# Start-value offset for the buffer-free semaphores: the Count and Ring classes, their waits, and a setup step on the Pool engine

A Trainium2 kernel in raw Bass, reviewed for correctness before it was run.

## The reference

~~~python
import numpy as np
import jax
import jax.numpy as jnp
def _softmax(x, axis=-1):
    return jax.nn.softmax(x, axis=axis)
def _gelu(x):
    return jax.nn.gelu(x, approximate=True)
def _silu(x):
    return jax.nn.silu(x)
def _sigmoid(x):
    return jax.nn.sigmoid(x)
def _layernorm(x, axis=-1, eps=1e-05):
    m = jnp.mean(x, axis=axis, keepdims=True)
    v = jnp.var(x, axis=axis, keepdims=True)
    return (x - m) / jnp.sqrt(v + eps)
def _scatter_add(tgt, idx, src, axis=0):
    return tgt.at[idx].add(src)
def _segment_sum(src, seg, n):
    return jax.ops.segment_sum(src, seg, n)
kernel_name = 'mk_decoder_postln_d1_seqx_r4_a68001'
def setup_inputs(seed: int=0):
    np.random.seed(seed)
    _w = jnp.asarray
    def _rec_inputs():
        import jax
        import jax.numpy as jnp
        _rk = jax.random.key(seed)
        x = -0.0002928 + 1 * jax.random.normal(jax.random.fold_in(_rk, 1), (16, 256, 256), jnp.float32)
        _lenS = 256 - jax.random.randint(jax.random.fold_in(_rk, 7), (16,), 0, max(1, 256 // 4) + 1, jnp.int32)
        _lenS2 = 256 - jax.random.randint(jax.random.fold_in(_rk, 8), (16,), 0, max(1, 256 // 4) + 1, jnp.int32)
        _ctx_1024P = jax.random.normal(jax.random.fold_in(_rk, 11), (16, 16, 256), jnp.float32)
        _ctx_1024c = jax.random.dirichlet(jax.random.fold_in(_rk, 511), 0.3 * jnp.ones((16,), jnp.float32), (16, 256))
        _ctx_1024t = jnp.einsum('bsk,bkd->bsd', _ctx_1024c, _ctx_1024P)
        _ctx_1024t = _ctx_1024t * jax.lax.rsqrt(jnp.mean(jnp.square(_ctx_1024t)) + 1e-12) * 0.953939
        ctx_1024 = -1.39393e-06 + 0.999914 * (_ctx_1024t + 0.3 * jax.random.normal(jax.random.fold_in(_rk, 611), (16, 256, 256), jnp.float32))
        _validS = jnp.arange(256)[None, :] < _lenS[:, None]
        _validS2 = jnp.arange(256)[None, :] < _lenS2[:, None]
        _causal = jnp.tril(jnp.ones((256, 256), dtype=bool))
        mask_BxS2_if1 = jnp.where(jnp.ones((16, 256), dtype=bool), 1, 0).astype(jnp.int32)
        return (x, ctx_1024, mask_BxS2_if1)
    x, ctx_1024, mask_BxS2_if1 = _rec_inputs()
    def _L0_attn_setup():
        import jax, jax.numpy as jnp
        import numpy as np
        D = 256
        D_FFN = 512
        CHUNK = 64
        def rms_norm(x, g, eps=1e-06):
            norm = jax.lax.rsqrt(jnp.mean(x * x, axis=-1, keepdims=True) + eps)
            return x * norm * g
        def bit_linear(x, w):
            x_scale = jnp.clip(jnp.max(jnp.abs(x), axis=-1, keepdims=True), 1e-05, None)
            x_q = jnp.clip(jnp.round(x / x_scale * 127.0), -128, 127)
            w_mean = jnp.mean(w)
            w_c = w - w_mean
            w_scale = jnp.clip(jnp.mean(jnp.abs(w_c)), 1e-05, None)
            w_q = jnp.clip(jnp.round(w_c / w_scale), -1, 1)
            y = jnp.einsum('bsi,oi->bso', x_q, w_q) * (w_scale * x_scale / 127.0)
            return y
        def chunked_scan(decay, value, chunk_size=CHUNK):
            b, s, d = decay.shape
            pad = (chunk_size - s % chunk_size) % chunk_size
            if pad > 0:
                decay = jnp.pad(decay, ((0, 0), (0, pad), (0, 0)), constant_values=1.0)
                value = jnp.pad(value, ((0, 0), (0, pad), (0, 0)), constant_values=0.0)
            n = (s + pad) // chunk_size
            dc = decay.reshape(b, n, chunk_size, d)
            vc = value.reshape(b, n, chunk_size, d)
            log_dc = jnp.log(jnp.clip(dc, 1e-10, None))
            cum_decay = jnp.exp(jnp.cumsum(log_dc, axis=2))
            weighted = vc / jnp.clip(cum_decay, 1e-10, None)
            intra = cum_decay * jnp.cumsum(weighted, axis=2)
            cd_t = jnp.moveaxis(cum_decay, 1, 0)
            in_t = jnp.moveaxis(intra, 1, 0)
            def step(state, inputs):
                cd_c, intra_c = inputs
                chunk_states = intra_c + cd_c * state[:, None, :]
                return (chunk_states[:, -1], chunk_states)
            init = jnp.zeros((b, d), dtype=decay.dtype)
            _, states = jax.lax.scan(step, init, (cd_t, in_t))
            states = jnp.moveaxis(states, 0, 1).reshape(b, n * chunk_size, d)
            return states[:, :s]
        def make_decay_bias(d):
            q = d // 4
            return jnp.concatenate([jnp.full((q,), -2.2, jnp.float32), jnp.zeros((2 * q,), jnp.float32), jnp.full((d - 3 * q,), 4.6, jnp.float32)])
        key = jax.random.key(seed)
        ks = jax.random.split(key, 7)
        b, s = (4, 1024)
        return {'x': jax.random.normal(ks[0], (b, s, D), jnp.float32), 'w_gate': jax.random.normal(ks[1], (D_FFN, D), jnp.float32) * 0.02, 'w_down': jax.random.normal(ks[2], (D, D_FFN), jnp.float32) * 0.02, 'w_a': jax.random.normal(ks[3], (D, D), jnp.float32) * 0.02, 'w_i': jax.random.normal(ks[4], (D, D), jnp.float32) * 0.02, 'w_v': jax.random.normal(ks[5], (D, D), jnp.float32) * 0.02, 'decay_bias': make_decay_bias(D), 'g_pre': jnp.ones((D,), jnp.float32), 'g_post': jnp.ones((D,), jnp.float32)}
    _L0_attn_all = _L0_attn_setup()
    _L0_attn_in = {k: v for k, v in _L0_attn_all.items() if k in ('w_gate', 'w_down', 'w_a', 'w_i', 'w_v', 'decay_bias', 'g_pre', 'g_post')}
    del _L0_attn_all
    def _L0_xattn_setup():
        import jax, jax.numpy as jnp
        import numpy as np
        B, S, E, H = (2, 512, 256, 16)
        D = E // H
        SCALE = 1.0 / np.sqrt(D)
        def rope_tables(seq_len, dim, dtype=jnp.float32):
            inv_freq = 1.0 / 10000.0 ** (jnp.arange(0, dim, 2, dtype=dtype) / dim)
            t = jnp.arange(seq_len, dtype=dtype)
            freqs = t[:, None] * inv_freq[None, :]
            emb = jnp.concatenate([freqs, freqs], axis=-1)
            return (jnp.cos(emb)[None, None], jnp.sin(emb)[None, None])
        def apply_rope(x, cos, sin):
            x2 = jnp.stack([-x[..., 1::2], x[..., 0::2]], axis=-1).reshape(x.shape)
            return x * cos + x2 * sin
        key = jax.random.key(seed)
        ks = jax.random.split(key, 12)
        std = 1.0 / np.sqrt(E)
        inp = {'query': jax.random.normal(ks[0], (B, S, E), jnp.float32), 'key': jax.random.normal(ks[1], (B, S, E), jnp.float32), 'value': jax.random.normal(ks[2], (B, S, E), jnp.float32), 'mask': jnp.ones((B, S), jnp.int32), 'Wq': jax.random.normal(ks[3], (E, E), jnp.float32) * std, 'bq': jax.random.normal(ks[4], (E,), jnp.float32) * std, 'Wk': jax.random.normal(ks[5], (E, E), jnp.float32) * std, 'bk': jax.random.normal(ks[6], (E,), jnp.float32) * std, 'Wv': jax.random.normal(ks[7], (E, E), jnp.float32) * std, 'bv': jax.random.normal(ks[8], (E,), jnp.float32) * std, 'Wo': jax.random.normal(ks[9], (E, E), jnp.float32) * std, 'bo': jax.random.normal(ks[10], (E,), jnp.float32) * std}
        return inp
    _L0_xattn_all = _L0_xattn_setup()
    _L0_xattn_in = {k: v for k, v in _L0_xattn_all.items() if k in ('Wq', 'bq', 'Wk', 'bk', 'Wv', 'bv', 'Wo', 'bo')}
    del _L0_xattn_all
    def _L0_ffn_setup():
        import jax, jax.numpy as jnp
        import numpy as np
        import math
        D_IN = 256
        FEATURES = (1024, 1024, 256)
        BATCH, SEQ = (8, 512)
        def _conn_dense(kernel_bool, x):
            w = jnp.where(kernel_bool, jnp.float32(1.0), jnp.float32(-1.0))
            return x @ w
        key = jax.random.key(seed)
        kx, kk0, kk1, kk2 = jax.random.split(key, 4)
        x = jax.random.normal(kx, (BATCH, SEQ, D_IN), dtype=jnp.float32)
        k0 = jax.random.randint(kk0, (2 * D_IN, FEATURES[0]), 0, 2).astype(jnp.bool_)
        k1 = jax.random.randint(kk1, (FEATURES[0], FEATURES[1]), 0, 2).astype(jnp.bool_)
        k2 = jax.random.randint(kk2, (FEATURES[1], FEATURES[2]), 0, 2).astype(jnp.bool_)
        s0 = jnp.asarray(1.0 / math.sqrt(2 * D_IN), dtype=jnp.float32)
        s1 = jnp.asarray(1.0 / math.sqrt(FEATURES[0]), dtype=jnp.float32)
        s2 = jnp.asarray(1.0 / math.sqrt(FEATURES[1]), dtype=jnp.float32)
        return {'x': x, 'k0': k0, 'k1': k1, 'k2': k2, 's0': s0, 's1': s1, 's2': s2}
    _L0_ffn_all = _L0_ffn_setup()
    _L0_ffn_in = {k: v for k, v in _L0_ffn_all.items() if k in ('k0', 'k1', 'k2', 's0', 's1', 's2')}
    del _L0_ffn_all
    return {'x': x, 'ctx_1024': ctx_1024, 'mask_BxS2_if1': mask_BxS2_if1, 'L0_attn_w_gate': _L0_attn_in['w_gate'], 'L0_attn_w_down': _L0_attn_in['w_down'], 'L0_attn_w_a': _L0_attn_in['w_a'], 'L0_attn_w_i': _L0_attn_in['w_i'], 'L0_attn_w_v': _L0_attn_in['w_v'], 'L0_attn_decay_bias': _L0_attn_in['decay_bias'], 'L0_attn_g_pre': _L0_attn_in['g_pre'], 'L0_attn_g_post': _L0_attn_in['g_post'], 'L0_xattn_Wq': _L0_xattn_in['Wq'], 'L0_xattn_bq': _L0_xattn_in['bq'], 'L0_xattn_Wk': _L0_xattn_in['Wk'], 'L0_xattn_bk': _L0_xattn_in['bk'], 'L0_xattn_Wv': _L0_xattn_in['Wv'], 'L0_xattn_bv': _L0_xattn_in['bv'], 'L0_xattn_Wo': _L0_xattn_in['Wo'], 'L0_xattn_bo': _L0_xattn_in['bo'], 'L0_ffn_k0': _L0_ffn_in['k0'], 'L0_ffn_k1': _L0_ffn_in['k1'], 'L0_ffn_k2': _L0_ffn_in['k2'], 'L0_ffn_s0': _L0_ffn_in['s0'], 'L0_ffn_s1': _L0_ffn_in['s1'], 'L0_ffn_s2': _L0_ffn_in['s2']}
def reference(x, ctx_1024, mask_BxS2_if1, L0_attn_w_gate, L0_attn_w_down, L0_attn_w_a, L0_attn_w_i, L0_attn_w_v, L0_attn_decay_bias, L0_attn_g_pre, L0_attn_g_post, L0_xattn_Wq, L0_xattn_bq, L0_xattn_Wk, L0_xattn_bk, L0_xattn_Wv, L0_xattn_bv, L0_xattn_Wo, L0_xattn_bo, L0_ffn_k0, L0_ffn_k1, L0_ffn_k2, L0_ffn_s0, L0_ffn_s1, L0_ffn_s2):
    import jax
    import jax.numpy as jnp
    def _L0_attn_ref(x, w_gate, w_down, w_a, w_i, w_v, decay_bias, g_pre, g_post):
        import jax, jax.numpy as jnp
        import numpy as np
        D = 256
        D_FFN = 512
        CHUNK = 64
        def rms_norm(x, g, eps=1e-06):
            norm = jax.lax.rsqrt(jnp.mean(x * x, axis=-1, keepdims=True) + eps)
            return x * norm * g
        def bit_linear(x, w):
            x_scale = jnp.clip(jnp.max(jnp.abs(x), axis=-1, keepdims=True), 1e-05, None)
            x_q = jnp.clip(jnp.round(x / x_scale * 127.0), -128, 127)
            w_mean = jnp.mean(w)
            w_c = w - w_mean
            w_scale = jnp.clip(jnp.mean(jnp.abs(w_c)), 1e-05, None)
            w_q = jnp.clip(jnp.round(w_c / w_scale), -1, 1)
            y = jnp.einsum('bsi,oi->bso', x_q, w_q) * (w_scale * x_scale / 127.0)
            return y
        def chunked_scan(decay, value, chunk_size=CHUNK):
            b, s, d = decay.shape
            pad = (chunk_size - s % chunk_size) % chunk_size
            if pad > 0:
                decay = jnp.pad(decay, ((0, 0), (0, pad), (0, 0)), constant_values=1.0)
                value = jnp.pad(value, ((0, 0), (0, pad), (0, 0)), constant_values=0.0)
            n = (s + pad) // chunk_size
            dc = decay.reshape(b, n, chunk_size, d)
            vc = value.reshape(b, n, chunk_size, d)
            log_dc = jnp.log(jnp.clip(dc, 1e-10, None))
            cum_decay = jnp.exp(jnp.cumsum(log_dc, axis=2))
            weighted = vc / jnp.clip(cum_decay, 1e-10, None)
            intra = cum_decay * jnp.cumsum(weighted, axis=2)
            cd_t = jnp.moveaxis(cum_decay, 1, 0)
            in_t = jnp.moveaxis(intra, 1, 0)
            def step(state, inputs):
                cd_c, intra_c = inputs
                chunk_states = intra_c + cd_c * state[:, None, :]
                return (chunk_states[:, -1], chunk_states)
            init = jnp.zeros((b, d), dtype=decay.dtype)
            _, states = jax.lax.scan(step, init, (cd_t, in_t))
            states = jnp.moveaxis(states, 0, 1).reshape(b, n * chunk_size, d)
            return states[:, :s]
        def make_decay_bias(d):
            q = d // 4
            return jnp.concatenate([jnp.full((q,), -2.2, jnp.float32), jnp.zeros((2 * q,), jnp.float32), jnp.full((d - 3 * q,), 4.6, jnp.float32)])
        h = rms_norm(x, g_pre)
        a = jax.nn.sigmoid(bit_linear(h, w_a) + decay_bias)
        i_gate = jax.nn.sigmoid(bit_linear(h, w_i))
        v = bit_linear(h, w_v)
        input_signal = jnp.sqrt(jnp.clip(1.0 - a * a, 1e-08, None)) * (i_gate * v)
        rec_out = chunked_scan(a, input_signal)
        ffn_out = bit_linear(jax.nn.silu(bit_linear(rms_norm(rec_out, g_post), w_gate)), w_down)
        return x + rec_out + ffn_out
    def _L0_xattn_ref(query, key, value, mask, Wq, bq, Wk, bk, Wv, bv, Wo, bo):
        import jax, jax.numpy as jnp
        import numpy as np
        B, S, E, H = (2, 512, 256, 16)
        D = E // H
        SCALE = 1.0 / np.sqrt(D)
        def rope_tables(seq_len, dim, dtype=jnp.float32):
            inv_freq = 1.0 / 10000.0 ** (jnp.arange(0, dim, 2, dtype=dtype) / dim)
            t = jnp.arange(seq_len, dtype=dtype)
            freqs = t[:, None] * inv_freq[None, :]
            emb = jnp.concatenate([freqs, freqs], axis=-1)
            return (jnp.cos(emb)[None, None], jnp.sin(emb)[None, None])
        def apply_rope(x, cos, sin):
            x2 = jnp.stack([-x[..., 1::2], x[..., 0::2]], axis=-1).reshape(x.shape)
            return x * cos + x2 * sin
        b, sq, _ = query.shape
        sk = key.shape[1]
        Q = (query @ Wq.T + bq).reshape(b, sq, H, D).transpose(0, 2, 1, 3)
        K = (key @ Wk.T + bk).reshape(b, sk, H, D).transpose(0, 2, 1, 3)
        V = (value @ Wv.T + bv).reshape(b, sk, H, D).transpose(0, 2, 1, 3)
        cos_q, sin_q = rope_tables(sq, D)
        cos_k, sin_k = rope_tables(sk, D)
        Q = apply_rope(Q, cos_q, sin_q)
        K = apply_rope(K, cos_k, sin_k)
        scores = jnp.einsum('bhqd,bhkd->bhqk', Q, K) * SCALE
        neg_inf = jnp.finfo(scores.dtype).min
        scores = jnp.where(mask[:, None, None, :] == 0, neg_inf, scores)
        attn = jax.nn.softmax(scores, axis=-1)
        out = jnp.einsum('bhqk,bhkd->bhqd', attn, V)
        out = out.transpose(0, 2, 1, 3).reshape(b, sq, E)
        return out @ Wo.T + bo
    def _L0_ffn_ref(x, k0, k1, k2, s0, s1, s2):
        import jax, jax.numpy as jnp
        import numpy as np
        import math
        D_IN = 256
        FEATURES = (1024, 1024, 256)
        BATCH, SEQ = (8, 512)
        def _conn_dense(kernel_bool, x):
            w = jnp.where(kernel_bool, jnp.float32(1.0), jnp.float32(-1.0))
            return x @ w
        h = jnp.concatenate([x, -x], axis=-1)
        h = s0 * _conn_dense(k0, h)
        h = jax.nn.relu(h) * 2
        h = s1 * _conn_dense(k1, h)
        h = jax.nn.relu(h) * 2
        h = s2 * _conn_dense(k2, h)
        return h
    x = _layernorm(x + _L0_attn_ref(x, L0_attn_w_gate, L0_attn_w_down, L0_attn_w_a, L0_attn_w_i, L0_attn_w_v, L0_attn_decay_bias, L0_attn_g_pre, L0_attn_g_post), axis=-1)
    x = _layernorm(x + _L0_xattn_ref(x, ctx_1024, ctx_1024, mask_BxS2_if1, L0_xattn_Wq, L0_xattn_bq, L0_xattn_Wk, L0_xattn_bk, L0_xattn_Wv, L0_xattn_bv, L0_xattn_Wo, L0_xattn_bo), axis=-1)
    x = _layernorm(x + _L0_ffn_ref(x, L0_ffn_k0, L0_ffn_k1, L0_ffn_k2, L0_ffn_s0, L0_ffn_s1, L0_ffn_s2), axis=-1)
    return x
_drawn_inputs = setup_inputs
def setup_inputs(seed=0):
    import zlib
    import numpy as np
    out = dict(_drawn_inputs(seed))
    spreads = {'L0_attn_g_pre': (1.0, 0.6), 'L0_attn_g_post': (1.0, 0.6)}
    factors = {'L0_attn_w_gate': 3.915,
     'L0_attn_w_down': 3.876,
     'L0_attn_w_a': 8.0,
     'L0_attn_w_i': 8.0,
     'L0_xattn_bq': 5.01,
     'L0_xattn_bk': 8.0}
    for name, (base, spread) in spreads.items():
        noise = np.random.default_rng([zlib.crc32(name.encode()), seed]).standard_normal(out[name].shape)
        drawn = base * np.exp(spread * noise) if base else spread * noise
        out[name] = jnp.asarray(drawn.astype(out[name].dtype))
    for name, factor in factors.items():
        out[name] = (out[name] * factor).astype(out[name].dtype)
    return out
~~~

## The kernel before

This version passed the check below.

Parts that the change does not touch are left out, as marked.

~~~python
from contextlib import ExitStack
import numpy as np
import concourse.bass as bass
from concourse import mybir
F32 = mybir.dt.float32
BF16 = mybir.dt.bfloat16
F16 = mybir.dt.float16
U8 = mybir.dt.uint8
I32 = mybir.dt.int32
ALU = mybir.AluOpType
ACT = mybir.ActivationFunctionType
AX = mybir.AxisListType
RADD = bass.bass_isa.ReduceOp.add
P = 128
NB, S, D = 16, 256, 256
H, DH = 16, 16
F_GATE = 512
F_FFN = 1024
CHUNK = 64
T = 512
G = NB * S // T
NT = T // P
CT = D // P
SEQS = T // S
HG = 4
NHG = H // HG
VW = 32
PARTS_Q = (0, 0, 1, 0, 2, 1)
PARTS_K = (0, 1, 0, 2, 0, 1)
R_MASK = len(PARTS_Q) * DH
R_MAX = R_MASK + 1
K_SCORE = R_MASK + 1
K_SHIFTED = R_MASK + 3
ROUND = 12582912.0
NEG = -3.3895313892515355e38
U_SCALE = 1e10
W1_SCALE = 1.0 / 16.0
A_ITEMS = (
    [("xqT", c, 1) for c in range(CT)]
    + [("iv", 0, 1), ("iv", 1, 1), ("a", 0, 1), ("iv", 2, 1), ("iv", 3, 1), ("a", 1, 1)]
    + [("aT", c, 1) for c in range(CT)] + [("ivT", c, 1) for c in range(CT)]
    + [("rec", p, 1) for p in range(2)]
    + [("rqT", c, 1) for c in range(CT)]
    + [("gate", t, 1) for t in range(NT)]
    + [("sqT", c, 1) for c in range(F_GATE // P)]
    + [("down", p, 1) for p in range(2)]
    + [("x1T", c, 1) for c in range(CT)]
    + [("kv", t, 1) for t in range(NT)]
    + [("q", p, 1) for p in range(2)]
    + [("krT", c, 1) for c in range(CT)]
    + [("qrT", c, 1) for c in range(CT)]
)
B_ITEMS = (
    [("score", u, 1) for u in range(NT * NHG)]
    + [("maxT", 0, 1)]
    + [("shifted", u, 1) for u in range(2 * SEQS * NHG)]
    + [("oTok", t, 1) for t in range(NT)]
    + [("oT", 0, 1), ("wo", 0, 1), ("x2T", 0, 1)]
)
C_ITEMS = (
    [("l0", m, 1) for m in range(F_FFN // P)]
    + [("l1", m, 1) for m in range(F_FFN // P)]
    + [("l2", p, 1) for p in range(2)]
)
class Count:
    def __init__(self, sem, per):
        self.sem, self.per = sem, per
    def wait(self, eng, g, k, then=None):
        eng.wait_ge(self.sem, g * self.per + k)
        if then is not None:
            then()
class Ring:
    def __init__(self, items, slots, full, free):
        assert len(items) % slots == 0
        self.where, n_full, n_free = {}, [0] * slots, [0] * slots
        self.readers = {(name, k): readers for name, k, readers in items}
        for n, (name, k, readers) in enumerate(items):
            s = n % slots
            self.where[(name, k)] = (s, n_full[s], n_free[s])
            n_full[s] += 1
            n_free[s] += readers
        self.full = [Count(x, n) for x, n in zip(full, n_full)]
        self.free = [Count(x, n) for x, n in zip(free, n_free)]
    def slot(self, name, k=0):
        return self.where[(name, k)][0]
    def wait_free(self, pe, g, name, k=0, then=None):
        s, _, freed = self.where[(name, k)]
        self.free[s].wait(pe, g, freed, then)
    def wait_full(self, eng, g, name, k=0, then=None):
        s, filled, _ = self.where[(name, k)]
        self.full[s].wait(eng, g, filled + 1, then)
    def wait_released(self, eng, g, name, k=0, then=None):
        s, _, freed = self.where[(name, k)]
        self.free[s].wait(eng, g, freed + self.readers[(name, k)], then)
    def fill(self, ins, name, k=0):
        ins.then_inc(self.full[self.slot(name, k)].sem, 1)
    def release(self, ins, name, k=0):
        ins.then_inc(self.free[self.slot(name, k)].sem, 1)
def build(nc, A, out):
    with ExitStack() as ctx:
        def sb(name, shape, dt):
            return ctx.enter_context(nc.sbuf_tensor(name, shape, dt))
        def sem(name):
            return ctx.enter_context(nc.semaphore(name))
        def count(name, per):
            return Count(sem(name), per)
        bankA = ctx.enter_context(nc.psum_tensor("bankA", [P, 512], F32))
        bankV = ctx.enter_context(nc.psum_tensor("bankV", [P, 512], F32))
        slotB = [ctx.enter_context(nc.psum_tensor(f"slotB{i}", [P, 1024], F32)) for i in range(2)]
        slotC = [ctx.enter_context(nc.psum_tensor(f"slotC{i}", [P, 512], F32)) for i in range(2)]
        w_iva = sb("w_iva", [P, CT, 3 * D], BF16)
        w_gate = sb("w_gate", [P, CT, F_GATE], BF16)
        w_down = sb("w_down", [P, F_GATE // P, D], BF16)
        w_kv = sb("w_kv", [P, CT, 2 * D], F32)
        w_q = sb("w_q", [P, CT, D], F32)
        w_o = sb("w_o", [P, CT, D], F32)
        w_0 = sb("w_0", [P, CT, F_FFN], F16)
        w_1 = sb("w_1", [P, F_FFN // P, F_FFN], F16)
        w_2 = sb("w_2", [P, F_FFN // P, D], F16)
        ident = sb("ident", [P, P], F32)
        rows = sb("rows", [P, 6, D], F32)
        g_pre, g_post, bk, bq, bv, bo = (rows[:, i, :] for i in range(6))
        rope = sb("rope", [P, 2, 2, DH], F32)
        dbias = sb("dbias", [P, CT], F32)
        svec = sb("svec", [P, 3], F32)
        cst = sb("cst", [P, 8], F32)
        neg_round, one1 = cst[:, 0:1], cst[:, 1:2]
        half4 = sb("half4", [P, NT], F32)
        one4 = sb("one4", [P, NT], F32)
        wstat = sb("wstat", [P, 8, 5], F32)
        wsk = wstat[:, 6, :]
        fsc = sb("fsc", [P, 12], F32)
        x = sb("x", [P, NT, D], F32)
        x2r = x
        xg = sb("xg", [P, NT, D], F32)
        iv = sb("iv", [P, NT, D], F32)
        ya = sb("ya", [P, NT, D], F32)
        av = sb("av", [P, CT, T], F32)
        sq = sb("sq", [P, CT, T], F32)
        rec = sb("rec", [P, CT, T], F32)
        sg = sb("sg", [P, NT, F_GATE], F32)
        u = sg[:, 0:2, :]
        restart = sb("restart", [P, CT, T], F32)
        xqT = sb("xqT", [P, CT, T], BF16)
        sqT = rec[:, :, :].rearrange("p c t -> p (c t)").bitcast(BF16).rearrange("p (k t) -> p k t", t=T)
        x1 = sb("x1", [P, NT, D], F32)
        xb = x1
        x1T = iv[:, :, :].rearrange("p n d -> p (n d)").rearrange("p (c t) -> p c t", t=T)
        cT = sb("cT", [P, CT, T], F32)
        kb, kt1, kt2 = (b[:, :, :].rearrange("p c t -> p (c t)").rearrange("p (n d) -> p n d", n=NT)
                        for b in (av, sq, rec))
        qb, qt1, qt2 = ya, iv, xg
        part01 = sg[:, 2:4, :].rearrange("p n f -> p (n f)").bitcast(BF16)\
            .rearrange("p (i c t) -> p i c t", i=2, t=T)
        part = [part01[:, 0], part01[:, 1], xqT]
        rest = sg[:, 0:2, :]
        v_aug = sb("v_aug", [P, NT, H, VW], F32)
        q_st = sb("q_st", [P, H, T], BF16)
        k_st = sb("k_st", [P, H, T], BF16)
        st = sb("st", [P, 24, NT], F32)
        bn = sb("bn", [P, NT, 6], F32)
        mv = sb("mv", [P, NT, 2], F32)
        rstd = sb("rstd", [P, NT], F32)
        idle = sb("idle", [P, 66], F32)
        junk = sb("junk", [P, D], BF16)
        nmax = sb("nmax", [P, P], F32)
        m_hi = sb("m_hi", [NT * H, P], BF16)
        m_lo = sb("m_lo", [NT * H, P], BF16)
        pr = [sb(f"pr{i}", [P, 2, HG, S], F32) for i in range(2)]
        oS = sb("oS", [P, NHG, T], F32)
        rden = sb("rden", [P, NT, H], F32)
        oN = sb("oN", [P, NT, D], F32)
        oT = oS[:, 0:CT, :]
        x2 = sb("x2", [P, NT, D], F32)
        bn2 = sb("bn2", [P, NT, 6], F32)
        mv2 = sb("mv2", [P, NT, 2], F32)
        rstd2 = sb("rstd2", [P, NT], F32)
        xh = sb("xh", [P, CT, T], F16)
        xl = sb("xl", [P, CT, T], F16)
        h0h = sb("h0h", [P, F_FFN // P, T], F16)
        h0l = sb("h0l", [P, F_FFN // P, T], F16)
        h1h = sb("h1h", [P, F_FFN // P, T], F16)
        h1l = sb("h1l", [P, F_FFN // P, T], F16)
        y = x2
        bn3 = sb("bn3", [P, NT, 6], F32)
        mv3 = sb("mv3", [P, NT, 2], F32)
        rstd3 = sb("rstd3", [P, NT], F32)
        w5 = q_st[:, :, :].rearrange("p h t -> p (h t)").bitcast(F32)[:, 0:3 * CT * D + 2 * CT * F_GATE]
        SPLIT5 = [0, CT * D, 2 * CT * D, 3 * CT * D, 3 * CT * D + CT * F_GATE, 3 * CT * D + 2 * CT * F_GATE]
        k8 = k_st[:, :, :].rearrange("p h t -> p (h t)").bitcast(U8)
        n0, n1, n2 = 2 * CT * F_FFN, (F_FFN // P) * F_FFN, (F_FFN // P) * D
        k0_8 = k8[:, 0:n0].rearrange("p (k n) -> p k n", n=F_FFN)
        k1_8 = k8[:, n0:n0 + n1].rearrange("p (k n) -> p k n", n=F_FFN)
        k2_8 = k8[:, n0 + n1:n0 + n1 + n2].rearrange("p (k n) -> p k n", n=D)
        mask_s = oS[0:NB, 0, 0:S].bitcast(I32)
        mneg = oS[0:NB, 1, 0:S // 2].bitcast(BF16)
        scr = nc.dram_tensor("scr", [2, 3, D, T], BF16).ap()
        mscr = nc.dram_tensor("mscr", [NB * S], BF16).ap()
        w_in = sem("w_in")
        prep = sem("prep")
        prep_sum = sem("prep_sum")
        consts = sem("consts")
        m_out = sem("m_out")
        ready = sem("ready")
        ringA = Ring(A_ITEMS, 1, [sem("a_full")], [sem("a_free")])
        ringB = Ring(B_ITEMS, 2, [sem("b_full0"), sem("b_full1")], [sem("b_free0"), sem("b_free1")])
        ringC = Ring(C_ITEMS, 2, [sem("c_full0"), sem("c_full1")], [sem("c_free0"), sem("c_free1")])
        x_in = count("x_in", 16)
        c_in = count("c_in", 16)
        ssq1 = count("ssq1", NT)
        mx1 = count("mx1", 1)
        sc1 = count("sc1", 1)
        q1 = count("q1", NT)
        ig_s = count("ig_s", NT)
        sq_s = count("sq_s", 1)
        rec_s = count("rec_s", CT * SEQS)
        ssq2 = count("ssq2", NT)
        mx2 = count("mx2", 1)
        sc2 = count("sc2", 1)
        q2 = count("q2", NT)
        mx3 = count("mx3", 1)
        sc3 = count("sc3", 1)
        q3 = count("q3", NT)
        mv_s = count("mv_s", 1)
        rstd_s = count("rstd_s", 1)
        x1_s = count("x1_s", NT)
        xb_s = count("xb_s", 1)
        kb_s = count("kb_s", NT)
        kr_s = count("kr_s", 1)
        qr_s = count("qr_s", 1)
        hi_s = count("hi_s", 2 * CT)
        ml_s = count("ml_s", 2)
        parts_out = count("parts_out", 2 * 3 * 16)
        st_in = count("st_in", (len(PARTS_Q) + len(PARTS_K) + 1) * 16)
        pv_done = count("pv_done", SEQS * NHG)
        pv_free = count("pv_free", SEQS * NHG)
        mhi_s = count("mhi_s", 1)
        max_in = count("max_in", 2 * NT * 16)
        mv2_s = count("mv2_s", 1)
        rstd2_s = count("rstd2_s", 1)
        x2_s = count("x2_s", NT)
        xh_s = count("xh_s", 1)
        h0h_s = count("h0h_s", F_FFN // P)
        h1h_s = count("h1h_s", F_FFN // P)
        mv3_s = count("mv3_s", 1)
        rstd3_s = count("rstd3_s", 1)
        y_s = count("y_s", NT)
        out_s = count("out_s", 16)
        dA = sem("dA")
        dB = sem("dB")
        dC = sem("dC")
        aA = sem("aA")
        pA = sem("pA")
        pB = sem("pB")
        pC = sem("pC")
        N_WIN = 16 * 15
        x_v = A["x"].rearrange("(n p) d -> p n d", p=P)
        cT_v = A["ctxT"].rearrange("(c p) t -> p c t", p=P)
        out_v = out.rearrange("(n p) d -> p n d", p=P)
        block = ctx.enter_context(nc.Block())
        @block.sync
        def _(sp):
            def load(dst, src):
                sp.dma_start(dst, src).then_inc(w_in, 16)
            for i, name in enumerate(("waT", "wiT", "wvT")):
                load(w5[:, SPLIT5[i]:SPLIT5[i + 1]].rearrange("p (k n) -> p k n", n=D),
                     A[name].rearrange("(k p) n -> p k n", p=P))
            load(w5[:, SPLIT5[3]:SPLIT5[4]].rearrange("p (k n) -> p k n", n=F_GATE),
                 A["wgT"].rearrange("(k p) n -> p k n", p=P))
            load(w5[:, SPLIT5[4]:SPLIT5[5]].rearrange("p (k n) -> p k n", n=D),
                 A["wdT"].rearrange("(k p) n -> p k n", p=P))
            load(mask_s, A["mask"])
            load(svec[:, :], A["svec"])
            load(k0_8, A["k0"].rearrange("(k p) n -> p k n", p=P))
            load(k1_8, A["k1"].rearrange("(k p) n -> p k n", p=P))
            load(k2_8, A["k2"].rearrange("(k p) n -> p k n", p=P))
            load(rows[:, :, :], A["rows"])
            load(rope[:, :, :, :], A["rope"])
            load(dbias[:, :], A["dbias"])
            load(w_kv[:, :, :], A["wkvT"].rearrange("(k p) n -> p k n", p=P))
            sp.dma_start(w_q[:, :, :], A["wqT"].rearrange("(k p) n -> p k n", p=P)).then_inc(w_in, 16)
            sp.dma_start(w_o[:, :, :], A["woT"].rearrange("(k p) n -> p k n", p=P)).then_inc(w_in, 16)
            def load_x(g):
                tile, token = sp.snap(g * NT), sp.snap(g * T)
                x_free, c_free = (sp.snap(g * c.per) for c in (x1_s, kb_s))
                sp.wait_ge(x1_s.sem, x_free)
                sp.dma_start(x[:, :, :], x_v[:, bass.ds(tile, NT), :]).then_inc(x_in.sem, 16)
                sp.wait_ge(kb_s.sem, c_free)
                sp.dma_start(cT[:, :, :], cT_v[:, :, bass.ds(token, T)]).then_inc(c_in.sem, 16)
            def stack(g, n):
                if n == 0:
                    pv_done.wait(sp, g, 0)
                ml_s.wait(sp, g, n + 1)
                for i in range(3):
                    sp.dma_start(scr[n, i].rearrange("(c p) t -> p c t", p=P), part[i][:, :, :])\
                        .then_inc(parts_out.sem, 16)
                if n == 0:
                    sp.dma_start(k_st[R_MASK:R_MASK + 1, :, :],
                                 mscr[bass.ds(g * T, T)].rearrange("(o t) -> o t", o=1)
                                 .unsqueeze(1).broadcast_to([1, H, T])).then_inc(st_in.sem, 16)
                parts_out.wait(sp, g, 3 * 16 * (n + 1))
                dst, which = ((k_st, PARTS_K), (q_st, PARTS_Q))[n]
                for s, i in enumerate(which):
                    sp.dma_start(dst[DH * s:DH * (s + 1), :, :],
                                 scr[n, i].rearrange("(h d) t -> d h t", d=DH)).then_inc(st_in.sem, 16)
            def store(g):
                tile, full = sp.snap(g * NT), sp.snap(g * y_s.per + NT)
                sp.wait_ge(y_s.sem, full)
                sp.dma_start(out_v[:, bass.ds(tile, NT), :], y[:, :, :]).then_inc(out_s.sem, 16)
            sp.wait_ge(ready, 1)
            sp.dma_start(mscr.rearrange("(b s) -> b s", s=S), mneg).then_inc(m_out, 16)
            sp.wait_ge(m_out, 16)
            with sp.Fori(0, G) as g:
                load_x(g)
                stack(g, 0)
                stack(g, 1)
                store(g)
            sp.wait_ge(out_s.sem, G * 16)
        @block.gpsimd
        def _(pool):
            pool.memset(ident[:, :], 0.0).then_inc(consts, 1)
            pool.memset(cst[:, 0:1], -ROUND)
            pool.memset(cst[:, 1:2], 1.0)
            pool.memset(half4[:, :], -0.5)
            pool.memset(one4[:, :], -1.0)
            pool.memset(restart[:, :, :], 0.0)
            pool.memset(nmax[:, :], 0.0)
            pool.memset(idle[:, :], 0.0)
            pool.memset(v_aug[:, :, :, :], 1.0)
            pool.wait_ge(consts, 1)
            pool.affine_select(out=ident[:, :], in_=ident[:, :], compare_op=ALU.not_equal, fill=1.0,
                               base=0, pattern=[[-1, P]], channel_multiplier=1).then_inc(consts, 1)
            pool.wait_ge(prep, 5)
            pool.partition_all_reduce(wstat[:, 1, :], wstat[:, 0, :], P, RADD).then_inc(prep_sum, 1)
            pool.wait_ge(prep, 17)
            pool.partition_all_reduce(wstat[:, 4, :], wstat[:, 3, :], P, RADD).then_inc(prep_sum, 1)
            pool.wait_ge(w_in, 16 * 16)
            def spare():
                spares[0] = spares[0] % 64 + 1
                pool.tensor_tensor(idle[:, spares[0]:spares[0] + 1], idle[:, 0:1], idle[:, 0:1], ALU.add)
            spares = [0]
            N_PA, N_PB, N_PC = 19, 2, 2
            k = {"A": 0, "B": 0, "C": 0}
            def link(g, stage, ins):
                s, n = {"A": (pA, N_PA), "B": (pB, N_PB), "C": (pC, N_PC)}[stage]
                ins.then_inc(s, 1)
                k[stage] += 1
                pool.wait_ge(s, g * n + k[stage])
                spare()
            def inv_root(g, stage, dst, src, scale, eps):
                link(g, stage, pool.tensor_scalar(dst, src, scale, eps, ALU.mult, ALU.add))
                link(g, stage, pool.tensor_tensor(dst, dst, half4[:, :], ALU.pow))
            def factors(g, ssq, mx, base, scales):
                n, xs, rc, c = (st[:, base + i, :] for i in range(4))
                if ssq is None:
                    link(g, "A", pool.tensor_scalar(xs, mx, 1e-5, None, ALU.max))
                else:
                    inv_root(g, "A", n, ssq, 1.0 / D, 1e-6)
                    link(g, "A", pool.tensor_tensor(xs, n, mx, ALU.mult))
                    link(g, "A", pool.tensor_scalar(xs, xs, 1e-5, None, ALU.max))
                for i, j in enumerate(scales):
                    pool.tensor_scalar(st[:, base + 4 + i, :], xs, wsk[:, j:j + 1], None, ALU.mult)
                link(g, "A", pool.tensor_tensor(rc, xs, one4[:, :], ALU.pow))
                if ssq is not None:
                    link(g, "A", pool.tensor_tensor(rc, rc, n, ALU.mult))
                return pool.tensor_scalar(c, rc, 127.0, None, ALU.mult)
            def a_stats1(g):
                ssq1.wait(pool, g, NT, then=spare)
                mx1.wait(pool, g, 1, then=spare)
                factors(g, st[:, 0, :], st[:, 1, :], 2, (0, 1, 2)).then_inc(sc1.sem, 1)
            def a_stats2(g):
                ssq2.wait(pool, g, NT, then=spare)
                mx2.wait(pool, g, 1, then=spare)
                factors(g, st[:, 9, :], st[:, 10, :], 11, (3,)).then_inc(sc2.sem, 1)
# ... lines 375 to 385 left out
            def rotate(g, b, t1, t2):
# ... lines 387 to 394 left out
                link(g, "A", ins)
                return pool.tensor_tensor(t1[:, :, :], t1[:, :, :], t2[:, :, :], ALU.add)
            def a_rotate_k(g):
                kb_s.wait(pool, g, NT, then=spare)
                rotate(g, kb, kt1, kt2).then_inc(kr_s.sem, 1)
            def a_rotate_q(g):
                ringA.wait_released(pool, g, "q", 1, then=spare)
                rotate(g, qb, qt1, qt2).then_inc(qr_s.sem, 1)
            def a_parts(g, n):
                ringA.wait_released(pool, g, ("krT", "qrT")[n], CT - 1, then=spare)
                if n:
                    parts_out.wait(pool, g, 3 * 16, then=spare)
                link(g, "A", pool.tensor_copy(part[1][:, :, :], rest[:, :, :]))
                pool.tensor_tensor(part[2][:, :, :], rest[:, :, :], part[1][:, :, :], ALU.subtract)\
                    .then_inc(ml_s.sem, 1)
            def b_norm(g):
                mv2_s.wait(pool, g, 1, then=spare)
# ... lines 412 to 419 left out
            with pool.Fori(0, G) as g:
# ... lines 421 to 431 left out
                c_norm(g)
                assert (k["A"], k["B"], k["C"]) == (N_PA, N_PB, N_PC), k
        @block.scalar
        def _(act):
            N_AA = 1
# ... lines 437 to 443 left out
            def a_squares1(g):
                x_in.wait(act, g, 16)
                for n in range(NT):
                    ssq1.wait(act, g, n)
                    act.activation(junk[:, :], x[:, n, :], ACT.Square, accum_out=st[:, 0, n:n + 1])\
                       .then_inc(ssq1.sem, 1)
            def a_unround(g, name, c, dst):
                ringA.wait_full(act, g, name, c)
# ... lines 452 to 472 left out
            def a_squares2(g):
                for p in range(2):
                    ringA.wait_full(act, g, "rec", p)
                    for e in range(2):
                        n = 2 * p + e
                        ssq2.wait(act, g, n)
                        ins = act.activation(junk[:, :], bankA[:, D * e:D * e + D], ACT.Square,
                                             accum_out=st[:, 9, n:n + 1])
                        ins.then_inc(ssq2.sem, 1)
            def a_silu(g):
                sc2.wait(act, g, 1)
# ... lines 484 to 491 left out
            def a_first_part(g, n):
                parts_out.wait(act, g, 3 * 16 * n)
                for c in range(CT):
                    ringA.wait_full(act, g, ("krT", "qrT")[n], c)
                    act.activation(part[0][:, c, :], bankA[:, :], ACT.Copy).then_inc(hi_s.sem, 1)
            def b_max_rows(g):
                max_in.wait(act, g, 0)
                ringB.wait_full(act, g, "maxT")
                act.activation(m_hi[:, :], slotB[ringB.slot("maxT")][0:NT * H, 0:P], ACT.Copy)\
# ... lines 501 to 503 left out
                for r, m in ((R_MAX, m_hi), (R_MAX + 1, m_lo)):
                    for n in range(NT):
                        act.dma_start(q_st[r:r + 1, :, n * P:(n + 1) * P], m[n * H:(n + 1) * H, :])\
                           .then_inc(max_in.sem, 16)
            def b_exp(g):
                for i in range(SEQS * NHG):
                    pv_done.wait(act, g, max(i - 1, 0))
                    for c in range(2):
                        ringB.wait_full(act, g, "shifted", 2 * i + c)
# ... lines 513 to 516 left out
                    if i >= 1:
                        b_values(g, i - 1)
                b_values(g, SEQS * NHG - 1)
            def b_values(g, i):
                pv_done.wait(act, g, i + 1)
                b, hg = divmod(i, NHG)
                act.activation(oS[:, hg, b * S:(b + 1) * S], bankV[:, 0:S], ACT.Copy).then_inc(pv_free.sem, 1)
            def b_oT(g):
                ringB.wait_full(act, g, "oT")
# ... lines 526 to 531 left out
            def c_first_part(g, name, m, dst, done):
                ringC.wait_full(act, g, name, m)
                act.activation(dst[:, m, :], slotC[ringC.slot(name, m)][:, :], ACT.Relu).then_inc(done.sem, 1)
            with act.Fori(0, G) as g:
                k.update(A=0)
# ... lines 537 to 556 left out
                for m in range(F_FFN // P):
                    c_first_part(g, "l1", m, h1h, h1h_s)
                assert k["A"] == N_AA, k
        @block.tensor
        def _(pe):
# ... lines 562 to 569 left out
            def a_project(g, name, k, out_cols, w, cols, xT, tiles):
                ringA.wait_free(pe, g, name, k)
                kt = xT.shape[1]
                for i, n in enumerate(tiles):
                    for c in range(kt):
                        ins = pe.matmul(bankA[:, i * out_cols:(i + 1) * out_cols],
# ... lines 576 to 592 left out
            def a_recurrence(g):
                rec_s.wait(pe, g, CT * SEQS)
                for p in range(2):
                    ringA.wait_free(pe, g, "rec", p)
# ... lines 597 to 615 left out
            def a_qkv(g):
                x1_s.wait(pe, g, NT)
                for c in range(CT):
                    a_transpose(g, "x1T", c, x1)
# ... lines 620 to 631 left out
            def b_scores(g):
                st_in.wait(pe, g, st_in.per)
                for n in range(NT):
                    b = n // 2
                    for hg in range(NHG):
                        un = n * NHG + hg
                        ringB.wait_free(pe, g, "score", un)
                        dst = slotB[ringB.slot("score", un)]
                        for j in range(HG):
                            h = hg * HG + j
                            ins = pe.matmul(dst[:, j * S:(j + 1) * S], q_st[0:K_SCORE, h, n * P:(n + 1) * P],
                                            k_st[0:K_SCORE, h, b * S:(b + 1) * S], start=True, stop=True)
                        ringB.fill(ins, "score", un)
            def b_max_transpose(g):
                for un in (NT * NHG - 2, NT * NHG - 1):
                    ringB.wait_released(pe, g, "score", un)
                ringB.wait_free(pe, g, "maxT")
                ins = pe.transpose(slotB[ringB.slot("maxT")][:, 0:P], nmax[:, :], ident[:, :])
                ringB.fill(ins, "maxT")
            def b_shifted(g, i):
                b, hg = divmod(i, NHG)
                for c in range(2):
                    ringB.wait_free(pe, g, "shifted", 2 * i + c)
                    dst = slotB[ringB.slot("shifted", 2 * i + c)]
                    n = 2 * b + c
                    for j in range(HG):
                        h = hg * HG + j
                        ins = pe.matmul(dst[:, j * S:(j + 1) * S], k_st[0:K_SHIFTED, h, n * P:(n + 1) * P],
                                        q_st[0:K_SHIFTED, h, b * S:(b + 1) * S], start=True, stop=True)
                    ringB.fill(ins, "shifted", 2 * i + c)
            def b_weighted(g, i):
                b, hg = divmod(i, NHG)
                pv_free.wait(pe, g, i)
                for c in range(2):
                    ringB.wait_released(pe, g, "shifted", 2 * i + c)
                    for j in range(HG):
                        ins = pe.matmul(bankV[j * VW:(j + 1) * VW, 0:S], v_aug[:, 2 * b + c, hg * HG + j, :],
                                        pr[i % 2][:, c, j, :], start=c == 0, stop=c == 1,
                                        tile_position=(0, j * VW))
                ins.then_inc(pv_done.sem, 1)
            def b_attend(g):
                max_in.wait(pe, g, max_in.per)
                for i in range(SEQS * NHG):
                    b_shifted(g, i)
                    if i >= 1:
                        b_weighted(g, i - 1)
                b_weighted(g, SEQS * NHG - 1)
            def b_project(g):
                pv_free.wait(pe, g, SEQS * NHG)
                for n in range(NT):
                    ringB.wait_free(pe, g, "oTok", n)
                    dst = slotB[ringB.slot("oTok", n)]
                    for hg in range(NHG):
                        ins = pe.transpose(dst[:, hg * P:(hg + 1) * P], oS[:, hg, n * P:(n + 1) * P], ident[:, :])
                    ringB.fill(ins, "oTok", n)
# ... lines 687 to 711 left out
            def c_layer(g, name, m, w, parts, kt):
                ringC.wait_free(pe, g, name, m)
                dst = slotC[ringC.slot(name, m)]
                for i, (a, c) in enumerate((a, c) for c in range(kt) for a in parts):
                    ins = pe.matmul(dst[:, :], w[:, c, m * P:(m + 1) * P], a[:, c, :],
                                    start=i == 0, stop=i == 2 * kt - 1)
                ringC.fill(ins, name, m)
            def c_last_layer(g, p):
                ringC.wait_free(pe, g, "l2", p)
                dst = slotC[ringC.slot("l2", p)]
                for e in range(2):
                    n = 2 * p + e
                    for i, (a, c) in enumerate((a, c) for c in range(F_FFN // P) for a in (h1h, h1l)):
                        ins = pe.matmul(dst[:, e * D:(e + 1) * D], a[:, c, n * P:(n + 1) * P], w_2[:, c, :],
                                        start=i == 0, stop=i == 2 * F_FFN // P - 1)
                ringC.fill(ins, "l2", p)
            def c_all(g):
                ringB.wait_released(pe, g, "x2T")
                for m in range(F_FFN // P):
                    c_layer(g, "l0", m, w_0, (xh, xl), CT)
                for m in (F_FFN // P - 2, F_FFN // P - 1):
                    ringC.wait_released(pe, g, "l0", m)
                for m in range(F_FFN // P):
                    c_layer(g, "l1", m, w_1, (h0h, h0l), F_FFN // P)
                for m in (F_FFN // P - 2, F_FFN // P - 1):
                    ringC.wait_released(pe, g, "l1", m)
                for p in range(2):
                    c_last_layer(g, p)
# ... lines 740 to 750 left out
        def _(dve):
# ... lines 752 to 771 left out
            for i in range(5):
                prepared(dve.tensor_reduce(wstat[:, 3, i:i + 1], w5s[i], AX.X, ALU.add,
                                           apply_absolute_value=True))
            assert steps[0] == 17
            dve.wait_ge(prep_sum, 2)
            for part_, size in ((small, D * D), (large, D * F_GATE)):
# ... lines 778 to 787 left out
            settle()
            for i, (dst, n) in enumerate(((w_iva[:, :, 2 * D:3 * D], D), (w_iva[:, :, 0:D], D),
                                          (w_iva[:, :, D:2 * D], D), (w_gate[:, :, :], F_GATE),
                                          (w_down[:, :, :], D))):
# ... lines 792 to 813 left out
            N = {"A": 11, "B": 8, "C": 4}
# ... lines 815 to 823 left out
            def bank2(b):
                return b[:, :].rearrange("p (n d) -> p n d", d=D)
            def over_tokens(row, n):
                return row.unsqueeze(1).broadcast_to([P, n, D])
            def a_scale(g):
                x_in.wait(dve, g, 16)
                link(g, "A", dve.tensor_tensor(xg[:, :, :], x[:, :, :], over_tokens(g_pre, NT), ALU.mult))
                dve.tensor_reduce(st[:, 1, :], xg[:, :, :], AX.X, ALU.max, apply_absolute_value=True)\
                   .then_inc(mx1.sem, 1)
            def a_round(g, src, factor, ready_, done):
# ... lines 834 to 843 left out
            def a_scans(g):
# ... lines 845 to 858 left out
                for c in range(CT):
                    for b in range(SEQS):
                        t = slice(b * S, (b + 1) * S)
                        dve.tensor_tensor_scan(rec[:, c, t], av[:, c, t], u[:, c, t], 0.0, ALU.mult, ALU.add)\
                           .then_inc(rec_s.sem, 1)
            def a_residual(g):
                for p in range(2):
                    n = slice(2 * p, 2 * p + 2)
                    ssq2.wait(dve, g, 2 * p + 2)
                    mark("A", dve.tensor_tensor(xg[:, n, :], bank2(bankA), over_tokens(g_post, 2), ALU.mult))
                    ins = dve.scalar_tensor_tensor(x2r[:, n, :], x[:, n, :], 2.0, bank2(bankA),
# ... lines 870 to 872 left out
                ringA.wait_released(dve, g, "rec", 1)
                dve.tensor_reduce(st[:, 10, :], xg[:, :, :], AX.X, ALU.max, apply_absolute_value=True)\
                   .then_inc(mx2.sem, 1)
            def a_gate_max(g):
                for n in range(NT):
                    ringA.wait_released(dve, g, "gate", n)
                    ins = dve.tensor_reduce(st[:, 16, n:n + 1], sg[:, n, :], AX.X, ALU.max,
                                            apply_absolute_value=True)
                ins.then_inc(mx3.sem, 1)
            def normalize(g, stage, src, bn_, mv_, done, rstd_, ready_, dst, out_sem):
# ... lines 883 to 894 left out
            def a_down(g):
# ... lines 896 to 902 left out
                ringA.wait_released(dve, g, "down", 1)
                normalize(g, "A", x2r, bn, mv, mv_s, rstd, rstd_s, x1, x1_s)
            def a_kv(g):
                for n in range(NT):
                    ringA.wait_full(dve, g, "kv", n)
                    dve.tensor_tensor(kb[:, n, :], bankA[:, 0:D], bk, ALU.add).then_inc(kb_s.sem, 1)
                    ins = dve.tensor_tensor(v_aug[:, n, :, 0:DH],
                                            bankA[:, D:2 * D].rearrange("p (h d) -> p h d", d=DH),
# ... lines 911 to 917 left out
            def a_rest(g, i):
                ml_s.wait(dve, g, i)
                for c in range(CT):
                    hi_s.wait(dve, g, CT * i + c + 1)
                    ins = dve.tensor_tensor(rest[:, c, :], bankA[:, :], part[0][:, c, :], ALU.subtract)
                    ringA.release(ins, ("krT", "qrT")[i], c)
            def b_max(g):
                for n in range(NT):
                    for hg in range(NHG):
                        un = n * NHG + hg
                        ringB.wait_full(dve, g, "score", un)
# ... lines 929 to 965 left out
            def c_out(g):
                out_s.wait(dve, g, 0)
                for p in range(2):
                    ringC.wait_full(dve, g, "l2", p)
                    ins = dve.scalar_tensor_tensor(y[:, 2 * p:2 * p + 2, :], bank2(slotC[ringC.slot("l2", p)]),
                                                   fsc[:, 5:6], x2[:, 2 * p:2 * p + 2, :], ALU.mult, ALU.add)
                    ringC.release(ins, "l2", p)
                for p in range(2):
                    ringC.wait_released(dve, g, "l2", p)
                normalize(g, "C", y, bn3, mv3, mv3_s, rstd3, rstd3_s, y, y_s)
            with dve.Fori(0, G) as g:
# ... lines 977 to 1007 left out
def kernel(**inputs):
# ... lines 1009 to 1031 left out
    aps = {n: nc.dram_tensor("in_" + n, v.shape, mybir.dt.from_np(v.dtype), kind="ExternalInput").ap()
           for n, v in arrays.items()}
    out = nc.dram_tensor("out", (NB * S, D), F32, kind="ExternalOutput").ap()
# ... lines 1035 to 1038 left out
~~~

## The change

Several semaphores guard buffer reuse, and on the first trip of the token-group loop their waits ask for a value of zero. The change gives each of these semaphores one increment at the start, from a tiny Pool memset, and raises every wait on them by one. Every wait in the loop then names a positive value that a real increment must reach, and `Count.wait` asserts this. An unused constant is removed as well.

~~~diff
--- before.py
+++ after.py
@@ -62,12 +62,13 @@
     + [("l1", m, 1) for m in range(F_FFN // P)]
     + [("l2", p, 1) for p in range(2)]
 )
 class Count:
-    def __init__(self, sem, per):
-        self.sem, self.per = sem, per
+    def __init__(self, sem, per, primed=False):
+        self.sem, self.per, self.base = sem, per, int(primed)
     def wait(self, eng, g, k, then=None):
-        eng.wait_ge(self.sem, g * self.per + k)
+        assert self.base + k > 0
+        eng.wait_ge(self.sem, g * self.per + (self.base + k))
         if then is not None:
             then()
 class Ring:
     def __init__(self, items, slots, full, free):
@@ -79,9 +80,9 @@
             self.where[(name, k)] = (s, n_full[s], n_free[s])
             n_full[s] += 1
             n_free[s] += readers
         self.full = [Count(x, n) for x, n in zip(full, n_full)]
-        self.free = [Count(x, n) for x, n in zip(free, n_free)]
+        self.free = [Count(x, n, primed=True) for x, n in zip(free, n_free)]
     def slot(self, name, k=0):
         return self.where[(name, k)][0]
     def wait_free(self, pe, g, name, k=0, then=None):
         s, _, freed = self.where[(name, k)]
@@ -101,10 +102,10 @@
         def sb(name, shape, dt):
             return ctx.enter_context(nc.sbuf_tensor(name, shape, dt))
         def sem(name):
             return ctx.enter_context(nc.semaphore(name))
-        def count(name, per):
-            return Count(sem(name), per)
+        def count(name, per, primed=False):
+            return Count(sem(name), per, primed)
         bankA = ctx.enter_context(nc.psum_tensor("bankA", [P, 512], F32))
         bankV = ctx.enter_context(nc.psum_tensor("bankV", [P, 512], F32))
         slotB = [ctx.enter_context(nc.psum_tensor(f"slotB{i}", [P, 1024], F32)) for i in range(2)]
         slotC = [ctx.enter_context(nc.psum_tensor(f"slotC{i}", [P, 512], F32)) for i in range(2)]
@@ -161,8 +162,9 @@
         bn = sb("bn", [P, NT, 6], F32)
         mv = sb("mv", [P, NT, 2], F32)
         rstd = sb("rstd", [P, NT], F32)
         idle = sb("idle", [P, 66], F32)
+        prime = sb("prime", [1, 16], F32)
         junk = sb("junk", [P, D], BF16)
         nmax = sb("nmax", [P, P], F32)
         m_hi = sb("m_hi", [NT * H, P], BF16)
         m_lo = sb("m_lo", [NT * H, P], BF16)
@@ -206,37 +208,37 @@
         ringB = Ring(B_ITEMS, 2, [sem("b_full0"), sem("b_full1")], [sem("b_free0"), sem("b_free1")])
         ringC = Ring(C_ITEMS, 2, [sem("c_full0"), sem("c_full1")], [sem("c_free0"), sem("c_free1")])
         x_in = count("x_in", 16)
         c_in = count("c_in", 16)
-        ssq1 = count("ssq1", NT)
+        ssq1 = count("ssq1", NT, primed=True)
         mx1 = count("mx1", 1)
         sc1 = count("sc1", 1)
         q1 = count("q1", NT)
         ig_s = count("ig_s", NT)
         sq_s = count("sq_s", 1)
         rec_s = count("rec_s", CT * SEQS)
-        ssq2 = count("ssq2", NT)
+        ssq2 = count("ssq2", NT, primed=True)
         mx2 = count("mx2", 1)
         sc2 = count("sc2", 1)
         q2 = count("q2", NT)
         mx3 = count("mx3", 1)
         sc3 = count("sc3", 1)
         q3 = count("q3", NT)
         mv_s = count("mv_s", 1)
         rstd_s = count("rstd_s", 1)
-        x1_s = count("x1_s", NT)
+        x1_s = count("x1_s", NT, primed=True)
         xb_s = count("xb_s", 1)
-        kb_s = count("kb_s", NT)
+        kb_s = count("kb_s", NT, primed=True)
         kr_s = count("kr_s", 1)
         qr_s = count("qr_s", 1)
         hi_s = count("hi_s", 2 * CT)
-        ml_s = count("ml_s", 2)
-        parts_out = count("parts_out", 2 * 3 * 16)
+        ml_s = count("ml_s", 2, primed=True)
+        parts_out = count("parts_out", 2 * 3 * 16, primed=True)
         st_in = count("st_in", (len(PARTS_Q) + len(PARTS_K) + 1) * 16)
-        pv_done = count("pv_done", SEQS * NHG)
-        pv_free = count("pv_free", SEQS * NHG)
+        pv_done = count("pv_done", SEQS * NHG, primed=True)
+        pv_free = count("pv_free", SEQS * NHG, primed=True)
         mhi_s = count("mhi_s", 1)
-        max_in = count("max_in", 2 * NT * 16)
+        max_in = count("max_in", 2 * NT * 16, primed=True)
         mv2_s = count("mv2_s", 1)
         rstd2_s = count("rstd2_s", 1)
         x2_s = count("x2_s", NT)
         xh_s = count("xh_s", 1)
@@ -244,17 +246,18 @@
         h1h_s = count("h1h_s", F_FFN // P)
         mv3_s = count("mv3_s", 1)
         rstd3_s = count("rstd3_s", 1)
         y_s = count("y_s", NT)
-        out_s = count("out_s", 16)
+        out_s = count("out_s", 16, primed=True)
         dA = sem("dA")
         dB = sem("dB")
         dC = sem("dC")
         aA = sem("aA")
         pA = sem("pA")
         pB = sem("pB")
         pC = sem("pC")
-        N_WIN = 16 * 15
+        primed = ringA.free + ringB.free + ringC.free + [
+            ssq1, ssq2, ml_s, parts_out, pv_done, pv_free, max_in, out_s, x1_s, kb_s]
         x_v = A["x"].rearrange("(n p) d -> p n d", p=P)
         cT_v = A["ctxT"].rearrange("(c p) t -> p c t", p=P)
         out_v = out.rearrange("(n p) d -> p n d", p=P)
         block = ctx.enter_context(nc.Block())
@@ -281,9 +284,9 @@
             sp.dma_start(w_q[:, :, :], A["wqT"].rearrange("(k p) n -> p k n", p=P)).then_inc(w_in, 16)
             sp.dma_start(w_o[:, :, :], A["woT"].rearrange("(k p) n -> p k n", p=P)).then_inc(w_in, 16)
             def load_x(g):
                 tile, token = sp.snap(g * NT), sp.snap(g * T)
-                x_free, c_free = (sp.snap(g * c.per) for c in (x1_s, kb_s))
+                x_free, c_free = (sp.snap(g * c.per + 1) for c in (x1_s, kb_s))
                 sp.wait_ge(x1_s.sem, x_free)
                 sp.dma_start(x[:, :, :], x_v[:, bass.ds(tile, NT), :]).then_inc(x_in.sem, 16)
                 sp.wait_ge(kb_s.sem, c_free)
                 sp.dma_start(cT[:, :, :], cT_v[:, :, bass.ds(token, T)]).then_inc(c_in.sem, 16)
@@ -314,9 +317,9 @@
                 load_x(g)
                 stack(g, 0)
                 stack(g, 1)
                 store(g)
-            sp.wait_ge(out_s.sem, G * 16)
+            sp.wait_ge(out_s.sem, G * 16 + 1)
         @block.gpsimd
         def _(pool):
             pool.memset(ident[:, :], 0.0).then_inc(consts, 1)
             pool.memset(cst[:, 0:1], -ROUND)
@@ -326,8 +329,10 @@
             pool.memset(restart[:, :, :], 0.0)
             pool.memset(nmax[:, :], 0.0)
             pool.memset(idle[:, :], 0.0)
             pool.memset(v_aug[:, :, :, :], 1.0)
+            for i, c in enumerate(primed):
+                pool.memset(prime[:, i:i + 1], 0.0).then_inc(c.sem, 1)
             pool.wait_ge(consts, 1)
             pool.affine_select(out=ident[:, :], in_=ident[:, :], compare_op=ALU.not_equal, fill=1.0,
                                base=0, pattern=[[-1, P]], channel_multiplier=1).then_inc(consts, 1)
             pool.wait_ge(prep, 5)
~~~

## The check

The check is the build for the chip, then a run in the instruction-level simulator with its race detector on. The run must end, and the outputs must be finite and agree with the reference within bounds. The ways it can end:

A. it passes
B. a data race: two accesses to the same memory (SBUF, PSUM or DRAM) that nothing orders, a PSUM bank conflict among them
C. a semaphore race: a wait that different increments can meet, or an increment or clear that is not ordered with a wait and can change what the wait sees
D. deadlock or hang: instructions wait on each other for ever, whether the build finds the cycle, the simulator stops, or the run times out
E. NaN or inf turns up in an output or on the way
F. wrong values: finite, but they differ from the reference by more than the check allows
G. a read of memory that was never written or still holds another tile's data, or an access out of bounds
H. the build refuses the kernel: no space, an operand or instruction that the hardware rules do not allow, or a check of the builder such as low-precision accumulation
I. the chip stops the program with an error

## The review, before the run

The arithmetic of the data path is untouched. The risk lies in semaphore counts, the new assertion, a removed name and 64 bytes of SBUF.

**Coverage of the prime.** `primed` holds `ringA.free` (1), `ringB.free` (2), `ringC.free` (2) and ten named counters, 15 in all. `prime` is `[1, 16]`, so columns 0 to 14 are in bounds. Each memset writes its own column and nothing reads them, so there is no data race. The ten names match the ten `count(..., primed=True)` declarations: ssq1, ssq2, x1_s, kb_s, ml_s, parts_out, pv_done, pv_free, max_in, out_s. A declared but unprimed counter would hang; there is none.

**Deadlock at start.** The prime loop stands before Pool's first wait, `pool.wait_ge(consts, 1)`. Pool reaches it unconditionally, so no first-trip wait can hold Pool back.

**Waits that bypass Count.** `load_x` now snaps `g * c.per + 1` for x1_s and kb_s. The final SP wait is `G * 16 + 1` = 129, against 8 stores × 16 plus 1 = 129. `store` uses y_s, which is not primed. `wait_free` and `wait_released` both go through `self.free[s].wait`, so both gain the one. `full` stays unprimed and waits for `filled + 1`.

**Can a wait be met by the wrong increments?** The prime must precede the first ordinary increment of each semaphore.
- Ring free: PE's `wait_free` at 1 precedes the fill, and the release follows the fill.
- ssq1, ssq2: ACT waits for `1 + n` before it increments.
- parts_out: ACT waits for 1 in `a_first_part`, then hi_s, DVE, Pool, ml_s, and only then SP's DMAs. SP's wait for 49 needs 1 + 3×16 exactly. In trip g, ACT's `96g + 1` is everything issued so far.
- ml_s: both increments come from Pool, and `a_rest` waits for 1 first.
- max_in: ACT waits for `128g + 1` before its eight DMAs; PE waits for `128g + 129`.
- pv_done and pv_free: SP and ACT wait on pv_done at 1, and PE waits on pv_free at 1 before the first `b_weighted`.
- out_s: DVE waits for `16g + 1` before writing y, and the store follows.
- x1_s, kb_s: SP waits for 1 before loading x and cT, from which both increments descend.

Every threshold equals the full sum of what can have been issued, so no subset reaches it.

**Mixed sources on DMA semaphores.** parts_out, max_in and out_s now take a Pool +1 besides DMA +16s. The Trainium skill's DMA page advises a dedicated semaphore, zero at first use, with waits at multiples of 16. That breaks here by exactly one. The partial counts of a transfer still cannot reach 49, 129 or 17 early, because the threshold moved by the same one. It fails only if a tool enforces the rule literally.

**The assertion.** `assert self.base + k > 0` stops the build if an unprimed counter is waited on with k = 0. All visible zero waits (the ring `free` counters, ssq1, ssq2, parts_out, max_in, pv_done, pv_free, ml_s, out_s) are on primed counters. Omitted lines could hold another, but it would fail at once.

**Removed `N_WIN`.** It was 240, while SP issues 16 loads, 256 in total, and Pool already waits for `16 * 16`. A wait for 240 of 256 pending would have been ambiguous in the passing version, so the constant was very probably dead.

**SBUF.** The tensors sum to about 211,800 bytes per partition, against about 208 KiB. Another 64 bytes fit, padding included.

**Buffer reuse, numerics, PSUM.** Each shifted wait requires the same real increments as before, so reuse orders are unchanged. Matmul groups and dtypes are untouched.

Least trust: the prime on the three DMA-incremented semaphores, with the omitted lines that might touch a primed semaphore's raw `.sem` second.

A 0.88, B 0.01, C 0.04, D 0.02, E 0.005, F 0.005, G 0.005, H 0.03, I 0.005.

Forecast: A.

## The result

The version passed the check.

## Which parts matter

Each of these was run through the same check:

- the change without its part at lines 285 to 330 (from `x_free, c_free = (sp.snap(g * c.per) for c in (x1_s, kb_s))`) of the kernel before: deadlocked ("DeadlockException: Deadlock detected! / simulate(): machine quiescent with 12 timeline(s) still parked — deadlock: /   core 0 I-169: parked on SemWait { wait: SyncWait { sync_type: semaphore, id: 118, ant_name: Some("ssq1"), wait_mode: sem_ge_reg, wait_value: None, wait_reg: Some("Pool_tmp_166") }, receive_overhead_ns: 35 }")

## Why

The change keeps every wait equivalent to the one it replaces: one early increment is added to each buffer-free semaphore, and every wait on it rises by one. What has to hold is that the two shifts match, and that the early increment comes before the ordinary ones.

**The increment must exist.** `primed` lists the five ring free counters and ten named ones. The Pool loop `pool.memset(prime[:, i:i + 1], 0.0).then_inc(c.sem, 1)` runs before Pool's first wait, so nothing can hold it back.

The run without lines 285 to 330 restores the old SP values and drops this loop, while the raised base stays. It deadlocked, and its message names `ssq1`.

In code order, ACT's first pass through `a_squares1` waits, after its wait on `x_in`, at `ssq1.wait(act, g, n)` for 0×4 + (1 + 0) = 1. Its own `.then_inc(ssq1.sem, 1)` comes after that wait. The only other increment is the missing Pool memset, so ACT waits for itself.

Pool's `ssq1.wait(pool, g, NT, then=spare)` asks for 5 and depends on ACT in turn. The register name `Pool_tmp_166` suggests that the quoted waiter is this Pool wait. The restored SP values in `load_x` ask for 0 on the first trip and could not block there.

**The increment must come first.** A ring slot is filled only after `wait_free` asks for at least 1, and a release follows a fill. ACT waits for 1 on `parts_out` before the chain that leads to SP's first DMA on it. `out_s`, `max_in`, `x1_s`, `kb_s` and `pv_free` have a like first wait. The ordinary increments therefore cannot stand in for the early one.

**Waits outside `Count`.** `load_x` builds its values by hand, now `sp.snap(g * c.per + 1)`. Had the `+ 1` been forgotten, SP would on the second trip wait for 4 on `kb_s`. The early increment plus three tiles reach 4, so that wait alone would no longer show that the fourth `kv` matmul has read `cT`. SP's program order would still cover it here: `load_x` of the second trip comes after `stack(g, 0)` of the first, whose wait on `ml_s` follows the release of `krT` and so, in the one-slot `ringA`, of all four `kv` tiles.

The wait on `x1_s`, which guards `x` (also `x2r`), would be weakened in the same way and is covered by the same order. At the end, `out_s` must reach 8×16 + 1 = 129; a wait for 128 could return before the last store has fully landed. These slips were not run separately, because the part left out restores the old values together with removing the loop.

**DMA counts.** SP waits for 1 + 48 = 49 on `parts_out` before it reads `scr` back. That is exactly the early increment plus three complete transfers, so a partial transfer does not satisfy it. The race detector accepted this, and also the mixture of a Pool increment with DMA increments on one semaphore.

**The assertion and space.** The build passed, so no wait in the omitted lines trips `assert self.base + k > 0`, `N_WIN` had no remaining user, and `prime` fits in SBUF.

**Not settled.** The message counts 12 parked timelines and prints one; the others are not shown. No run removes one early increment, one `+ 1` or one entry of `primed`. The version before also passed, so nothing shown proves that the early increments were needed for this check.

## On a chip

The Trainium skill's DMA page says to give a DMA semaphore to DMA alone, to have it at 0 at first DMA use, and to wait for multiples of 16. `parts_out`, `max_in` and `out_s` stand at 1 at first DMA use and are waited on at 16k + 1. No chip run is shown, so the simulator pass leaves open whether the chip or its runtime depends on that rule.

## The review in hindsight

The forecast was right. The deciding step was checking the fifteen entries of `primed` against the declarations, then looking for waits that bypass `Count`: "`load_x` now snaps `g * c.per + 1` for x1_s and kb_s" and the final 129. The remark that "A declared but unprimed counter would hang" agrees with the run that dropped the Pool loop.

One sentence claims too much: "Every threshold equals the full sum of what can have been issued". In `b_exp`, ACT waits on `pv_done` for `max(i - 1, 0)` plus the base. For i of 2 or more, `b_values(g, i - 2)` has by then already waited for that count and released `pv_free`, so PE may have issued the next `b_weighted` too. The count can thus stand above the threshold.

This is harmless for another reason: after the early increment, only PE increments `pv_done`, in program order. The argument for that semaphore should have rested on the single source.

The concern about mixed sources on the DMA semaphores was reasonable to rank first, and the review kept it as a doubt without turning it into a failure. Its figure of about 211,800 bytes is not confirmed; the run shows only that the tensors fit.

## What to carry to other kernels

When a semaphore is given a starting count, list every increment and every wait on it, including waits that use the raw semaphore or a hand-built register value, and check that both sides move by the same amount. Check that the starting increment stands where no wait can hold it back: with the raised waits kept and the starting increments removed, this kernel deadlocked. For a semaphore that DMAs issued from SP or ACT also increment, as here, work out that the new threshold still equals whole transfers plus the offset, and treat the skill's rule of zero at first use and multiples of 16 as an open point for the chip.
